# A change to a kernel

A Trainium2 kernel in Tile for eight cores. Each change is traced through the code before it is run; then its result is given, and at the end why.

## The inputs

From the reference program:

~~~python
kernel_name = 'mk_seq_preln_d1_jaxref_r8_4b14d4'
_drawn_inputs = setup_float32
def setup_float32(seed: int=0):
    np.random.seed(seed)
    _w = jnp.asarray
    def _L0_attn_setup():
        import jax, jax.numpy as jnp
        import numpy as np
        HEADS = 16
        def _fm(t):
            return jax.nn.elu(t) + 1.0
        key = jax.random.key(0)
        ks = jax.random.split(key, 9)
        B, N, D = (4, 1024, 128)
        s = 1.0 / np.sqrt(D)
        return {'x': jax.random.normal(ks[0], (B, N, D), dtype=jnp.float32), 'wq': jax.random.normal(ks[1], (D, D), dtype=jnp.float32) * s, 'bq': jnp.zeros((D,), dtype=jnp.float32), 'wk': jax.random.normal(ks[2], (D, D), dtype=jnp.float32) * s, 'bk': jnp.zeros((D,), dtype=jnp.float32), 'wv': jax.random.normal(ks[3], (D, D), dtype=jnp.float32) * s, 'bv': jnp.zeros((D,), dtype=jnp.float32), 'wo': jax.random.normal(ks[4], (D, D), dtype=jnp.float32) * s, 'bo': jnp.zeros((D,), dtype=jnp.float32)}
    _L0_attn_in = _L0_attn_setup()
    def _L0_ffn_setup():
        import jax, jax.numpy as jnp
        import numpy as np
        B, S, D, E, F = (2, 256, 128, 8, 512)
        key = jax.random.key(0)
        ks = jax.random.split(key, 4)
        return {'hidden_states': jax.random.normal(ks[0], (B, S, D), dtype=jnp.float32), 'Wr': jax.random.normal(ks[1], (D, E), dtype=jnp.float32) * (1.0 / np.sqrt(D)), 'W1': jax.random.normal(ks[2], (E, D, F), dtype=jnp.float32) * (1.0 / np.sqrt(D)), 'b1': jnp.zeros((E, F), dtype=jnp.float32), 'W2': jax.random.normal(ks[3], (E, F, D), dtype=jnp.float32) * (1.0 / np.sqrt(F)), 'b2': jnp.zeros((E, D), dtype=jnp.float32)}
    _L0_ffn_in = _L0_ffn_setup()
    _d = {'L0_attn_x': _L0_attn_in['x'], 'L0_attn_wq': _L0_attn_in['wq'], 'L0_attn_bq': _L0_attn_in['bq'], 'L0_attn_wk': _L0_attn_in['wk'], 'L0_attn_bk': _L0_attn_in['bk'], 'L0_attn_wv': _L0_attn_in['wv'], 'L0_attn_bv': _L0_attn_in['bv'], 'L0_attn_wo': _L0_attn_in['wo'], 'L0_attn_bo': _L0_attn_in['bo'], 'L0_ffn_Wr': _L0_ffn_in['Wr'], 'L0_ffn_W1': _L0_ffn_in['W1'], 'L0_ffn_b1': _L0_ffn_in['b1'], 'L0_ffn_W2': _L0_ffn_in['W2'], 'L0_ffn_b2': _L0_ffn_in['b2']}
    _x0 = _d['L0_attn_x']
    _d['L0_attn_x'] = jax.random.normal(jax.random.fold_in(jax.random.key(0), 1), (4, 512, 128), dtype=_x0.dtype)
    del _x0
    return _d
def setup_float32(seed=0):
    import zlib
    import numpy as np
    out = dict(_drawn_inputs(seed))
    spreads = {'L0_attn_bq': (0.0, 2.0),
     'L0_attn_bk': (0.0, 2.0),
     'L0_attn_bv': (0.0, 0.1),
     'L0_attn_bo': (0.0, 0.1),
     'L0_ffn_b1': (0.0, 0.314),
     'L0_ffn_b2': (0.0, 0.1)}
    factors = {}
    for name, (base, spread) in spreads.items():
        noise = np.random.default_rng([zlib.crc32(name.encode()), seed]).standard_normal(out[name].shape)
        drawn = base * np.exp(spread * noise) if base else spread * noise
        out[name] = jnp.asarray(drawn.astype(out[name].dtype))
    for name, factor in factors.items():
        out[name] = (out[name] * factor).astype(out[name].dtype)
    return out
def setup_inputs():
    return {k: jnp.asarray(v).astype(jnp.bfloat16) for k, v in setup_float32(0).items()}
~~~

## The kernel

This version passes the check below.

~~~python
from concourse import bass, mybir
F32 = mybir.dt.float32
BF = mybir.dt.bfloat16
U32 = mybir.dt.uint32
ACT = mybir.ActivationFunctionType
ALU = mybir.AluOpType
def input_shard_spec():
    return {"L0_attn_x": (("core_a", "core_b"), None, None)}
def kernel(tc, ins, outs):
    nc = tc.nc
    out = outs[0]
    W = {k.replace("L0_attn_", "").replace("L0_ffn_", ""): v[tuple(slice(None) for _ in v.shape)] for k, v in ins.items()}
    V, S, T, G, Y = nc.vector, nc.scalar, nc.tensor, nc.gpsimd, nc.sync
    with tc.sbuf_pool(name="sb", bufs=1) as sb, tc.psum_pool(name="ps", bufs=1) as ps:
        def st(shape, dt=BF, name=None):
            return sb.tile(shape, dt, name=name, tag=name)
        def bank(b, shape, name, dt=F32):
            return ps.tile(shape, dt, name=name, tag=f"b{b}")
        xa = st([128, 4, 128], name="xa")
        xo = st([128, 2, 128], name="xo")
        wkv = st([128, 256], name="wkv")
        wq = st([128, 128], name="wq")
        wr = st([128, 8], name="wr")
        WOx = st([128, 264], name="WOx")
        bkv = st([2, 256], name="bkv")
        bq = st([2, 128], name="bq")
        bo = st([128, 1], name="bo")
        b1 = st([8, 512], name="b1")
        b2 = st([8, 128], name="b2")
        w1 = st([128, 8, 512], name="w1")
        w2 = st([128, 8, 512], name="w2")
        xv = W["x"][0].rearrange("(p j) d -> p j d", j=4)
        Y.dma_start(out=xa[:], in_=xv)
        S.preload_act_table_set("natural_log_exp_and_others")
        S.dma_start(out=wkv[:, 128:256], in_=W["wv"])
        Y.dma_start(out=wkv[:, 0:128], in_=W["wk"])
        hsp = Y.partition_id() % 2
        hpe = T.partition_id() % 2
        onesf = st([128, 512], name="onesf")
        V.memset(onesf[:], 1.0)
        V.memset(bkv[:, 0:128], 1.0)
        V.memset(bkv[:, 128:256], 0.0)
        V.memset(bq[:], 1.0)
        Y.dma_start(out=wq[:], in_=W["wq"])
        S.dma_start(out=bkv[0:1, 0:128], in_=W["bk"].unsqueeze(0))
        Y.dma_start(out=bkv[0:1, 128:256], in_=W["bv"].unsqueeze(0))
        S.dma_start(out=bq[0:1, :], in_=W["bq"].unsqueeze(0))
        Y.dma_start(out=xo[:], in_=xv[:, bass.ds(hsp * 2, 2), :])
        S.dma_start(out=WOx[:, 128:256], in_=W["wo"])
        Y.dma_start(out=wr[:], in_=W["Wr"])
        Y.dma_start(out=w1[:], in_=W["W1"].rearrange("e d f -> d e f"))
        Y.dma_start(out=w2[:], in_=W["W2"].rearrange("e (p c) d -> p e (c d)", c=4))
        epsc = st([128, 1], F32, name="epsc")
        epsz = st([128, 1], F32, name="epsz")
        neg1 = st([128, 1], F32, name="neg1")
        V.memset(epsc[:], 1e-5)
        V.memset(neg1[:], -1.0)
        V.memset(epsz[:], 1e-6)
        v1 = st([128, 4, 256], name="v1")
        CW = st([128, 272], name="CW")
        ident = CW[:, 128:256]
        G.affine_select(ident, onesf[:, 0:128], [[-1, 128]], ALU.is_equal, 0.0, base=0, channel_multiplier=1)
        bm = st([128, 128], name="bm")
        bmt = st([128, 128], name="bmt")
        G.affine_select(bmt[:].rearrange("p (a b) -> p a b", b=8), onesf[:, 0:128].rearrange("p (a b) -> p a b", b=8),
                        [[-8, 16], [0, 8]], ALU.is_ge, 0.0, base=0, channel_multiplier=1)
        G.affine_select(bm[:].rearrange("p (a b) -> p a b", b=8), bmt[:].rearrange("p (a b) -> p a b", b=8),
                        [[8, 16], [0, 8]], ALU.is_ge, 0.0, base=7, channel_multiplier=-1)
        io8 = st([128, 8], F32, name="io8")
        G.iota(io8[:], [[1, 8]], base=0, channel_multiplier=0, allow_small_or_imprecise_dtypes=True)
        G.memset(v1[:, :, 128:256], 1.0)
        G.dma_start(out=bo[:], in_=W["bo"].unsqueeze(1))
        G.dma_start(out=b1[:], in_=W["b1"])
        G.dma_start(out=b2[:], in_=W["b2"])
        stt = st([128, 4, 6], F32, name="stt")
        mv = st([128, 4, 2], F32, name="mv")
        lnv = st([128, 4], F32, name="lnv")
        rs = st([128, 4], F32, name="rs")
        xn = st([128, 4, 128], name="xn")
        xnT = st([128, 4, 128], name="xnT")
        for j in range(4):
            V.bn_stats(stt[:, j, :], xa[:, j, :])
            if j % 2:
                V.bn_aggr(mv[:, j - 1, :], stt[:, j - 1, :])
                V.bn_aggr(mv[:, j, :], stt[:, j, :])
                sl = slice(j - 1, j + 1)
                S.activation(lnv[:, sl], mv[:, sl, 1], ACT.Ln, bias=epsc[:], scale=1.0)
                S.activation(rs[:, sl], lnv[:, sl], ACT.Exp, scale=-0.5)
        pT = [bank(0, [128, 2, 128], "pT0", BF), bank(3, [128, 2, 128], "pT1", BF)]
        for j in range(4):
            V.tensor_scalar(xn[:, j, :], xa[:, j, :], mv[:, j, 0:1], rs[:, j:j + 1], ALU.subtract, ALU.mult)
            T.transpose(pT[j // 2][:, j % 2, :], xn[:, j, :], ident)
        S.copy(xnT[:, 0:2, :], pT[0][:])
        V.tensor_copy(xnT[:, 2:4, :], pT[1][:])
        pkv = [bank(1, [128, 2, 256], "pkv0"), bank(2, [128, 2, 256], "pkv1")]
        ek = st([128, 4, 128], name="ek")
        kf = st([128, 4, 128], name="kf")
        for hf in range(2):
            for i in range(2):
                j = 2 * hf + i
                T.matmul(pkv[hf][:, i, :], xnT[:, j, :], wkv[:], start=True, stop=False)
                T.matmul(pkv[hf][:, i, :], onesf[0:2, 0:128], bkv[:], start=False, stop=True)
        pq = bank(4, [128, 256], "pq")
        T.matmul(pq[:], wq[:], xnT[:, bass.ds(hpe * 2, 2), :].rearrange("p a b -> p (a b)"), start=True, stop=False)
        T.matmul(pq[:], bq[:], onesf[0:2, 0:256], start=False, stop=True)
        for hf in range(2):
            sl = slice(2 * hf, 2 * hf + 2)
            S.activation(ek[:, sl, :], pkv[hf][:, :, 0:128], ACT.Exp, bias=neg1[:], scale=1.0)
            V.tensor_copy(v1[:, sl, 0:128], pkv[hf][:, :, 128:256])
            V.scalar_tensor_tensor(kf[:, sl, :], ek[:, sl, :], 1.0, pkv[hf][:, :, 0:128], ALU.min, ALU.max)
        eq_ = st([128, 256], name="eq_")
        qT = st([128, 256], name="qT")
        S.activation(eq_[:], pq[:], ACT.Exp, bias=neg1[:], scale=1.0)
        V.scalar_tensor_tensor(qT[:], eq_[:], 1.0, pq[:], ALU.min, ALU.max)
        pk = bank(5, [128, 2, 128], "pk")
        for j in range(4):
            T.matmul(pk[:], kf[:, j, :], v1[:, j, :], start=(j == 0), stop=(j == 3))
        BD = st([128, 2, 128], name="BD")
        V.tensor_tensor(BD[:], pk[:], bm[:].unsqueeze(1).broadcast_to([128, 2, 128]), ALU.mult)
        V.tensor_scalar(CW[:, 0:128], ident, 1.0 / 128, None, ALU.subtract)
        pset = bank(6, [128, 512], "pset")
        T.matmul(pset[:, 0:8], CW[:, 0:128], wr[:], start=True, stop=True)
        V.tensor_copy(CW[:, 256:264], pset[:, 0:8])
        V.tensor_tensor(CW[:, 264:272], pset[:, 0:8], CW[:, 256:264], ALU.subtract)
        pwT = bank(7, [128, 3, 128], "pwT", BF)
        T.transpose(pwT[:, 0, :], WOx[:, 128:256], ident)
        for t in range(2):
            T.transpose(pwT[:, 1 + t, :], xo[:, t, :], ident)
        woT = st([128, 3, 128], name="woT")
        S.copy(woT[:], pwT[:])
        xoT = woT[:, 1:3, :].rearrange("p a b -> p (a b)")
        pset2 = bank(6, [128, 512], "pset2")
        T.matmul(pset2[:, 0:128], woT[:, 0, :], CW[:, 0:128], start=True, stop=True)
        T.matmul(pset2[:, 128:136], woT[:, 0, :], CW[:, 256:264], start=True, stop=False)
        T.matmul(pset2[:, 128:136], woT[:, 0, :], CW[:, 264:272], start=False, stop=True)
        T.matmul(pset2[0:1, 136:400], bo[:], CW[:, 0:264], start=True, stop=True)
        BO = st([1, 264], name="BO")
        S.copy(WOx[:, 0:128], pset2[:, 0:128])
        S.copy(WOx[:, 256:264], pset2[:, 128:136])
        S.copy(BO[:], pset2[0:1, 136:400])
        p2 = [bank((7, 1)[t], [128, 136], f"p2{t}") for t in range(2)]
        pxT = [bank((0, 2)[t], [128, 128], f"pxT{t}") for t in range(2)]
        for t in range(2):
            ts = slice(128 * t, 128 * t + 128)
            T.matmul(p2[t][:, 0:136], xoT[:, ts], CW[:, 128:264], start=True, stop=False, skip_group_check=True)
            T.matmul(p2[t][:, 128:136], xoT[:, ts], CW[:, 264:272], start=False, stop=False, skip_group_check=True)
            T.matmul(p2[t][:, 0:136], onesf[0:1, 0:128], BO[:, 128:264], start=False, stop=False, skip_group_check=True)
            T.matmul(pxT[t][:], CW[:, 0:128], xoT[:, ts], start=True, stop=False)
            T.matmul(pxT[t][:], BO[:, 0:128], onesf[0:1, 0:128], start=False, stop=False)
        lz = st([128, 2, 128], F32, name="lz")
        zz = st([128, 2, 128], F32, name="zz")
        sc = st([128, 2, 128], name="sc")
        l8 = st([128, 2, 8], F32, name="l8")
        ix = st([128, 2, 8], U32, name="ix")
        eqn = st([128, 2, 8], name="eqn")
        st2 = st([128, 2, 6], F32, name="st2")
        mv2 = st([128, 2, 2], F32, name="mv2")
        ln2 = st([128, 2], F32, name="ln2")
        rn2 = st([128, 2], F32, name="rn2")
        nb = st([128, 2], F32, name="nb")
        ej = st([128, 2, 8], F32, name="ej")
        es = st([128, 2], F32, name="es")
        pmx = st([128, 2], F32, name="pmx")
        dg = st([128, 2, 128], name="dg")
        xc = st([128, 2, 128], name="xc")
        x2s = st([128, 2, 128], F32, name="x2s")
        xm = st([128, 2, 8, 128], name="xm")
        eqT = st([8, 2, 128], name="eqT")
        wsl = st([128, 2, 8], F32, name="wsl")
        h = st([128, 2, 512], name="h")
        acc = st([128, 2, 128], F32, name="acc")
        y = st([128, 2, 128], name="y")
        pdn = []
        for t in range(2):
            ts = slice(128 * t, 128 * t + 128)
            pden = bank((3, 5)[t], [128, 128], f"pden{t}")
            pnum = bank((4, 6)[t], [128, 128], f"pnum{t}")
            T.matmul(pden[:], BD[:, 1, :], qT[:, ts], start=True, stop=True)
            T.matmul(pnum[:], BD[:, 0, :], qT[:, ts], start=True, stop=True)
            pdn.append((pden, pnum))
        for t in range(2):
            S.activation(lz[:, t, :], pdn[t][0][:], ACT.Ln, bias=epsz[:], scale=1.0)
            S.activation(zz[:, t, :], lz[:, t, :], ACT.Exp, scale=-1.0)
            V.tensor_tensor(sc[:, t, :], pdn[t][1][:], zz[:, t, :], ALU.mult)
            T.matmul(p2[t][:, 0:136], sc[:, t, :], WOx[:, 128:264], start=False, stop=True, skip_group_check=True)
            T.matmul(pxT[t][:], WOx[:, 0:128], sc[:, t, :], start=False, stop=True)
        for t in range(2):
            V.bn_stats(st2[:, t, :], p2[t][:, 0:128])
            V.max(l8[:, t, :], p2[t][:, 128:136])
            V.bn_aggr(mv2[:, t, :], st2[:, t, :])
            S.activation(ln2[:, t:t + 1], mv2[:, t, 1:2], ACT.Ln, bias=epsc[:], scale=1.0)
            S.activation(rn2[:, t:t + 1], ln2[:, t:t + 1], ACT.Exp, scale=-0.5)
            V.max_index(ix[:, t, :], l8[:, t, :], p2[t][:, 128:136])
            V.tensor_scalar(eqn[:, t, :], io8[:], ix[:, t, 0:1], None, ALU.is_equal)
            S.copy(xc[:, t, :], pxT[t][:])
            V.tensor_scalar(dg[:, t, :], ident, rn2[:, t:t + 1], None, ALU.mult)
            pe = bank((3, 5)[t], [8, 128], f"peT{t}", BF)
            for g in range(2):
                pm = bank((4, 6)[g], [128, 4, 128], f"pm{t}{g}")
                for i in range(4):
                    T.matmul(pm[:, i, :], eqn[:, t, 4 * g + i:4 * g + i + 1].broadcast_to([128, 128]), dg[:, t, :], start=True, stop=True)
                V.tensor_tensor(xm[:, t, 4 * g:4 * g + 4, :], pm[:], xc[:, t, :].unsqueeze(1).broadcast_to([128, 4, 128]), ALU.mult)
            T.transpose(pe[:], eqn[:, t, :], ident)
            V.tensor_copy(eqT[:, t, :], pe[:])
            V.scalar_tensor_tensor(nb[:, t:t + 1], l8[:, t, 0:1], -1.0, rn2[:, t:t + 1], ALU.mult, ALU.mult)
            S.activation(ej[:, t, :], l8[:, t, :], ACT.Exp, bias=nb[:, t:t + 1], scale=rn2[:, t:t + 1], accum_out=es[:, t:t + 1])
            S.copy(x2s[:, t, :], p2[t][:, 0:128])
            V.reciprocal(pmx[:, t:t + 1], es[:, t:t + 1])
            V.tensor_scalar(wsl[:, t, :], eqn[:, t, :], pmx[:, t:t + 1], None, ALU.mult)
        p1 = [bank((0, 2)[t], [128, 4, 128], f"p1{t}") for t in range(2)]
        for t in range(2):
            for e in range(8):
                for c in range(4):
                    T.matmul(p1[t][:, c, :], w1[:, e, c::4], xm[:, t, e, :], start=(e == 0 and c == 0), stop=False, skip_group_check=True)
            for c in range(4):
                T.matmul(p1[t][:, c, :], b1[:, c::4], eqT[:, t, :], start=False, stop=True, skip_group_check=True)
            S.activation(h[:, t, :], p1[t][:].rearrange("p c t -> p (c t)"), ACT.Gelu)
        for t in range(2):
            pb2 = bank((3, 5)[t], [128, 128], f"pb2{t}")
            T.matmul(pb2[:], eqT[:, t, :], b2[:], start=True, stop=True)
            V.scalar_tensor_tensor(acc[:, t, :], pb2[:], pmx[:, t:t + 1], x2s[:, t, :], ALU.mult, ALU.add)
        groups = [(0, 4), (4, 6), (6, 7), (7, 8)]
        for t in range(2):
            for gi, (a, b) in enumerate(groups):
                po = bank((4, 6, 7, 1)[gi], [128, b - a, 128], f"po{t}{gi}")
                for c in range(4):
                    T.matmul(po[:], h[:, t, 128 * c:128 * c + 128], w2[:, a:b, 128 * c:128 * c + 128], start=(c == 0), stop=(c == 3))
                for e in range(a, b):
                    dst = y[:, t, :] if e == 7 else acc[:, t, :]
                    V.scalar_tensor_tensor(dst, po[:, e - a, :], wsl[:, t, e:e + 1], acc[:, t, :], ALU.mult, ALU.add)
        every = [st([128, 8, 128], name=f"every{t}") for t in range(2)]
        with tc.collective(replica_groups=[list(range(8))], shared_outs=[every[0][:], every[1][:]], sems=2) as cc:
            for t in range(2):
                cc.remote_dma_broadcast_einops(every[t][:], y[:, t, :], remote_sem=cc.sems[t], repeat="R p f -> S p R f")
            for t in range(2):
                cc.wait_inc(cc.sems[t], 16, acquire=[every[t][:]])
        for t in range(2):
            for b in range(4):
                Y.dma_start(out=out[b].rearrange("(p h t) d -> p t h d", h=2, t=2)[:, t], in_=every[t][:, 2 * b:2 * b + 2, :])
~~~

## The check

Each version is built for the chip and then run in the instruction-level simulator with its race detector on. The run must end, and the outputs must be finite and agree with the reference within bounds. A version can fail by a data race, a semaphore race, a deadlock, NaN or inf, wrong values, a read of memory that it has not written, or a refusal by the build. The simulator fills memory that was never written with NaN and refuses most reads of bytes that still belong to an earlier tile. Tile gives a tile its slot at its first write; tiles of one tag take their slots in the order in which the code first writes them, while other ready work may be reordered; a deadlock over slots is found when the kernel is built. The race detector takes semaphore waits and drains, with what follows from them, as order. Queue order serves between TensorE's matmuls and transposes, except in the row-tile case below; on another engine it does not order a compute instruction's write after an earlier compute instruction's read, whatever the distance. It also counts as data races, when nothing orders them, two engines on one PSUM bank and 32-partition quadrant, reads included; two matmuls from different row tiles of one tiling mode into one bank and quadrant; and two Pool instructions in which different Q7 cores both read or both write the same 16 partitions, the cores being counted from each operand's start partition. A wait on an engine's compute instruction covers its earlier compute instructions. Most reads of SBUF or PSUM bytes last written under another tensor's name are refused, padding included.

## Change 1, to the kernel above

~~~diff
--- before.py
+++ after.py
@@ -1,4 +1,4 @@
-from concourse import bass, mybir
+from concourse import bass, libnrt, mybir
 F32 = mybir.dt.float32
 BF = mybir.dt.bfloat16
 U32 = mybir.dt.uint32
@@ -45,7 +45,7 @@
         S.dma_start(out=bkv[0:1, 0:128], in_=W["bk"].unsqueeze(0))
         Y.dma_start(out=bkv[0:1, 128:256], in_=W["bv"].unsqueeze(0))
         S.dma_start(out=bq[0:1, :], in_=W["bq"].unsqueeze(0))
-        Y.dma_start(out=xo[:], in_=xv[:, bass.ds(hsp * 2, 2), :])
+        Y.dma_start(out=xo[:], in_=xv[:, bass.ds(hsp, 2, step=2), :])
         S.dma_start(out=WOx[:, 128:256], in_=W["wo"])
         Y.dma_start(out=wr[:], in_=W["Wr"])
         Y.dma_start(out=w1[:], in_=W["W1"].rearrange("e d f -> d e f"))
@@ -101,7 +101,7 @@
                 T.matmul(pkv[hf][:, i, :], xnT[:, j, :], wkv[:], start=True, stop=False)
                 T.matmul(pkv[hf][:, i, :], onesf[0:2, 0:128], bkv[:], start=False, stop=True)
         pq = bank(4, [128, 256], "pq")
-        T.matmul(pq[:], wq[:], xnT[:, bass.ds(hpe * 2, 2), :].rearrange("p a b -> p (a b)"), start=True, stop=False)
+        T.matmul(pq[:].rearrange("p (a b) -> p a b", a=2), wq[:], xnT[:, bass.ds(hpe, 2, step=2), :], start=True, stop=False)
         T.matmul(pq[:], bq[:], onesf[0:2, 0:256], start=False, stop=True)
         for hf in range(2):
             sl = slice(2 * hf, 2 * hf + 2)
@@ -230,10 +230,17 @@
                     V.scalar_tensor_tensor(dst, po[:, e - a, :], wsl[:, t, e:e + 1], acc[:, t, :], ALU.mult, ALU.add)
         every = [st([128, 8, 128], name=f"every{t}") for t in range(2)]
         with tc.collective(replica_groups=[list(range(8))], shared_outs=[every[0][:], every[1][:]], sems=2) as cc:
-            for t in range(2):
-                cc.remote_dma_broadcast_einops(every[t][:], y[:, t, :], remote_sem=cc.sems[t], repeat="R p f -> S p R f")
-            for t in range(2):
-                cc.wait_inc(cc.sems[t], 16, acquire=[every[t][:]])
-        for t in range(2):
-            for b in range(4):
-                Y.dma_start(out=out[b].rearrange("(p h t) d -> p t h d", h=2, t=2)[:, t], in_=every[t][:, 2 * b:2 * b + 2, :])
+            for arm in tc.SwitchCoreId([mybir.EngineType.Pool]):
+                r = arm.logical % 8
+                root = libnrt.PhysicalAddress.from_phys(
+                    libnrt.logical_to_physical_core_id(arm.logical - r, arm.node_id_4), node_id=arm.node_id_4)
+                mask = libnrt.get_dma_mask_from_physical(arm.pa.phys, root.phys)
+                for t in range(2):
+                    cc.remote_dma(every[t][:, r, :], y[:, t, :], remote_sem=cc.sems[t], pid=root.pnc,
+                                  routing_id=root.rid, dma_engine_mask=mask)
+                if r == 0:
+                    for t in range(2):
+                        cc.wait_inc(cc.sems[t], 96, acquire=[every[t][:]])
+        for t in range(2):
+            Y.dma_start(out=out.rearrange("b (p t h) d -> t p b (h d)", h=2, t=2)[t],
+                        in_=every[t][:].rearrange("p (b h) d -> p b (h d)", h=2))
~~~

### Trace

1. The diff by hunks.
 - Import: adds `libnrt`.
 - `xo` load: `bass.ds(hsp * 2, 2)` becomes `bass.ds(hsp, 2, step=2)`; axis j of `xv`, tile `xo` [128,2,128].
 - `pq` matmul: moving operand becomes `xnT[:, bass.ds(hpe, 2, step=2), :]`, output viewed as [128,2,128]; bank 4.
 - Collective: two broadcasts become a per-core arm on Pool with two `cc.remote_dma` to a root, into `every[t][:, r, :]`; the wait of 16 on every core becomes 96 under `if r == 0`.
 - Store: eight DMAs become two, with the `h` and `t` axes exchanged; `every0` and `every1` are read.

2. Token selection. `xv` maps token 4p+j to partition p, slot j. Before, half h took j = 2h, 2h+1. Now h=0 takes j = 0, 2 and h=1 takes j = 1, 3, so j = h + 2t. Can the largest start overrun? With two elements at step 2 the last index is 1 + 2 = 3, inside the extent of 4. The load still fills both rows of `xo`, 128 elements each.

3. Do Q and the residual agree? `xnT` index j holds normalized tokens 4p+j, since the transpose of `xn[:, j, :]` goes to `pT[j // 2][:, j % 2, :]` and the two copies fill 0:2 and 2:4. The new operand picks rows h and h+2, so columns 0:128 of `pq` are t=0 with j=h and columns 128:256 are t=1 with j=h+2. `xo[:, t, :]` holds the same j. The two sides match.

4. Is the new matmul legal? The moving operand has partition 128, then [256,2] and [1,128] in elements: 256 columns, below 512. The output view is the same 256 contiguous fp32, 1024 bytes, in one 2 KiB bank. The bias matmul adds onto the same columns with `start=False`. Stepping is in the free dimension only, so the partition rule of the Trainium skill's SBUF page is respected. K and V still use all four j, and their sum over tokens is unaffected by which queries a core owns.

5. Output order. `out.rearrange("b (p t h) d -> t p b (h d)")` gives token 4p + 2t + h, exactly j = h + 2t. The source `every[t]` viewed "p (b h) d -> p b (h d)" has rank 2b+h at row 2b+h. For core 0: b=0, h=0. For core 5: b=2, h=1. For core 7: b=3, h=1. These agree with the batch sharding over `core_a`, `core_b` and `partition_id() % 2`, just as the old `2 * b:2 * b + 2` read did. Each run is 256 bf16, contiguous in DRAM (token h then h+1) and in SBUF. Shape [128,4,256] equals the source shape. This hunk holds on a core whose `every` is full.

6. The semaphore constant. Before, eight senders met 16, so each sender contributed 2 per destination. Now `cc.remote_dma` carries `dma_engine_mask=mask`, and a wait of 96 averages 12 per sender. The DMA page of the Trainium skill says that each participating engine posts its own +1, and that the choice of DMA engine pins the links a route takes. Masks of 16 engines for the four cores on the root's die and 8 for the four on the other die would give 4×16 + 4×8 = 96. Masks of 16 throughout would give 128, and then 96 could be met with 32 increments missing. The body of `get_dma_mask_from_physical` is left out, so the total cannot be settled from these lines. A value that is neither 128 nor the old one fits a count by route, but this remains a risk of an early wait or of a hang.

7. Do the two semaphores mix? t=0 uses `cc.sems[0]` and `every[0]`; t=1 uses `cc.sems[1]` and `every[1]`. Rows r are disjoint in each tile: r=0 writes row 0, r=3 row 3, r=7 row 7. On the root, `acquire=[every[t][:]]` follows each wait, and the stores come after the collective block. No shared count is met by the other t's increments.

8. Source lifetime. `y` has its own tag and is not rewritten after the sends, so a sender that does not wait cannot lose its source to a later instruction here. The senders' reads of `y` follow the VectorE writes of e = 7 through the collective's operands, as in the broadcast form. How remote traffic is tracked inside the arm is not shown.

9. Who writes `every` on cores 1 to 7? Every send has `pid=root.pnc` and `routing_id=root.rid`, where the root is `arm.logical - r`, which is logical core 0 of the group of eight. Core 1 writes row 1 of core 0's tile, core 4 row 4, core 7 row 7. No line writes any byte of `every0` or `every1` on cores 1 to 7. The old broadcast, `repeat="R p f -> S p R f"`, filled all eight destinations; the new one fills one.

10. Who reads them there? The loop `for t in range(2): Y.dma_start(out=out.rearrange(...)[t], in_=every[t][:]...)` stands outside the arm and outside `if r == 0`. It runs on all eight cores. On core 3, for instance, it reads [128,8,128] of `every0`, a tile with its own tag that holds only the fill. The removed waits were also the only lines that made non-root copies valid. Does the declaration `shared_outs` close it? It lets the tile be declared an output of the collective so that a store may follow, but it puts no data in core 3's SBUF. Those cores read unwritten memory and copy NaN into their own `out`.

11. Does anything excuse cores other than 0? No line of the kernel names an output shard or limits the store to the root. Whether the comparison takes only core 0's copy is not printed. If it does, and unwritten DMA reads on other cores are tolerated, core 0 has the right values by steps 2 to 7.

12. Weighing. The token renumbering is consistent from load to store. The fault on the printed lines is the unguarded store on seven cores from tiles never written there, certain on every schedule. The count of 96 is a secondary doubt that only an unseen mask could settle. The forecast is a read of never-written memory at the final stores, with a pass left open should only the root's result count.

Verdict before the run: it reads memory that it has not written, or goes out of bounds (chance of passing: 45 in 100).

### Result

The version read memory that it had not written, or went out of bounds.

~~~text
concourse.bass_interp.WorkerFailure: Worker process crashed during simulation: 5 (exit code 1), 7 (exit code 1)
Worker 5 raised RuntimeError: Attempt to read data for sbuf tensor every0_487 (id: 64) accessed memory that's uninitialized
(The other workers' errors are in this exception's `raised`, and on stderr.)
~~~

## Trying a fix

Steps 9 and 10 found it: worker 5's message names `every0_487`, the `every[0]` that only the root receives; worker 7 crashed too, its text left out. Running the store only where all eight rows arrive, under the root's guard, removes the reads on the other cores; restoring the broadcast would undo the gather.

~~~diff
--- before.py
+++ after.py
@@ -242,5 +242,7 @@
                     for t in range(2):
                         cc.wait_inc(cc.sems[t], 96, acquire=[every[t][:]])
-        for t in range(2):
-            Y.dma_start(out=out.rearrange("b (p t h) d -> t p b (h d)", h=2, t=2)[t],
-                        in_=every[t][:].rearrange("p (b h) d -> p b (h d)", h=2))
+        for arm in tc.SwitchCoreId([mybir.EngineType.Pool]):
+            if arm.logical % 8 == 0:
+                for t in range(2):
+                    G.dma_start(out=out.rearrange("b (p t h) d -> t p b (h d)", h=2, t=2)[t],
+                                in_=every[t][:].rearrange("p (b h) d -> p b (h d)", h=2))
~~~

Only the root now reads `every0` and `every1`, after the join, where the wait is for the largest announced count, 96. The other seven cores have no reader left, so the message cannot recur. Two risks remain: the check may compare every core's `out`, which stays unwritten on seven cores, and 96 may not match the masks' total. The second switch on Pool may also be refused. A pass is somewhat more likely than not. Chance of passing: 62 in 100.

The patched version passed the check.

The run confirms that stores on the root alone suffice, that 96 is met, and that the seven other cores' `out` need not be written; it was not run on a chip. The patch cures the fault, since no core reads a tile that it never received. It gives up the Y queue for these stores, now issued from Pool, and any `out` on the other cores. Keeping them on Y under a switch for that engine was another option, not run.

## Why change 1 failed

The rule that decides the case comes from the check: a store's read of an SBUF tile that was never written is refused on whichever core makes it. Before the change the broadcast filled both tiles on all eight cores, and each core's stores waited for its own 16.

No wait could have mended the unguarded stores. `cc.wait_inc` only declares a count, and the join pads the other cores up to the root's 96, so their stores go ahead with nothing received.

On a chip the seven cores would copy leftover SBUF bytes into their own `out`. The root's rows would still come whole from the sends, so its result would stand, provided the other copies are ignored there too (not run).

The trace in hindsight. The forecast before the run was right. Steps 9 and 10 decided it: sends to the root alone, then an unguarded store on all cores.

Step 10 is false in "the removed waits were also the only lines that made non-root copies valid": the broadcast put the data there, and `cc.wait_inc` only made the later reads wait for it. Its "copy NaN into their own `out`" is not what the run shows either: worker 5 was refused at the read. Step 12's "a secondary doubt" about 96 is closed by the patched version, which keeps 96 and passes. So is step 11's question, since that version stores nothing on seven cores.

Step 6 rested on the left-out body of `get_dma_mask_from_physical`; its 4×16 + 4×8 = 96 was a guess, and the runs do not show how the 96 is made up.

To carry over. When a broadcast becomes a gather to one core, check on each other core who writes the receive buffer before any read left outside the root's branch.
